# A change to a kernel

A Trainium2 kernel in raw Bass. Each change is traced through the code before it is run; then its result is given, and at the end why.

## The inputs

From the reference program:

~~~python
kernel_name = 'mk_gps_d1_gnn_r8_5834b6'
~~~

The reference program's inputs, by name, type and shape:

~~~text
x: float32 [6250, 256]
src: int32 [106250]
dst: int32 [106250]
L0_gnn_ln_w: float32 [256]
L0_gnn_ln_b: float32 [256]
L0_gnn_W1: float32 [256, 512]
L0_gnn_att_src1: float32 [8, 64]
L0_gnn_att_dst1: float32 [8, 64]
L0_gnn_b1: float32 [512]
L0_gnn_W2: float32 [512, 256]
L0_gnn_att_src2: float32 [1, 256]
L0_gnn_att_dst2: float32 [1, 256]
L0_gnn_b2: float32 [256]
L0_mix_t: float32 [4]
L0_mix_w_qkv: float32 [256, 384]
L0_mix_mem_kv: float32 [2, 4, 32, 4]
L0_mix_w_out: float32 [128, 256]
L0_mix_b_out: float32 [256]
L0_mix_g_out: float32 [256]
L0_mix_g_pre: float32 [256]
L0_ffn_gate_w: float32 [256, 8]
L0_ffn_gate_b: float32 [8]
L0_ffn_w1: float32 [8, 256, 1024]
L0_ffn_b1: float32 [8, 1024]
L0_ffn_w2: float32 [8, 1024, 256]
L0_ffn_b2: float32 [8, 256]
~~~

## The kernel

This version passes the check below. Parts that the changes do not touch are left out, as marked.

~~~python
from contextlib import ExitStack
import math
import concourse.bass as bass
from concourse import mybir
F32 = mybir.dt.float32
I32 = mybir.dt.int32
BF16 = mybir.dt.bfloat16
ALU = mybir.AluOpType
ACT = mybir.ActivationFunctionType
X = mybir.AxisListType.X
RMAX = bass.bass_isa.ReduceOp.max
IndexOn = bass.IndirectOffsetOnAxis
P = 128
N, D = 6250, 256
# ... lines 15 to 17 left out
E = 106250
GROUP = 2 * P
GROUPS = -(-E // GROUP)
CROSS = TILES - 1
STEPS = GROUPS + CROSS
# ... lines 23 to 30 stand in the diff
ROW1 = 2 * HALF
ROW2 = D + 2
# ... lines 33 to 39 left out
EXPERTS, FF = 8, 1024
# ... lines 41 to 45 left out
def tiles(eng, first, last, unroll):
    whole = (last - first) // unroll
    if whole > 1:
        with eng.Fori(0, whole) as i:
            for u in range(unroll):
                yield i * unroll + (first + u), (first + u) % unroll
    else:
        whole = 0
    for s in range(first + whole * unroll, last):
        yield s, s % unroll
def turns(eng, first, last, ring):
    whole = (last - first) // ring
    with eng.Fori(0, whole) as i:
        for u in range(ring):
            yield i * ring + (first + u), (first + u) % ring, i + (first + u) // ring
    for s in range(first + whole * ring, last):
        yield s, s % ring, s // ring
# ... lines 63 to 74 stand in the diff
    def at(self, base):
        self.base, self.n = base, 0
    def link(self, ins):
        self.n += 1
        ins.then_inc(self.sem, 1)
        self.eng.wait_ge(self.sem, self.base + self.n)
    def closed(self, per_step):
        assert self.n == per_step, self.n
def carver(arena):
    taken = [0]
    def place(name, shape):
        n = math.prod(shape[1:])
        part = arena[:, taken[0]:taken[0] + n]
# ... lines 88 to 95 left out
def gps_program(nc, x, src, dst, ln_w, ln_b, W1, att_s1, att_d1, b1, W2, att_s2, att_d2, b2,
# ... lines 97 to 99 left out
    with root:
# ... lines 101 to 111 left out
        def allocator(stack):
            def sb(name, shape, dt=F32):
                return stack.enter_context(nc.sbuf_tensor(name, shape, dt))
            def sem(name):
                taken.append(nc.alloc_semaphore(name=name))
# ... lines 117 to 119 left out
        PS = root.enter_context(nc.psum_tensor("PS", [P, 8, 512], F32))
# ... lines 121 to 125 left out
        SRC = sb("SRC", [P, SLOTS], I32)
        DST = sb("DST", [P, SLOTS])
        TK = sb("TK", [1, STEPS], I32)
# ... lines 129 to 145 left out
        weights = sb("weights", [P, 8 * FF + 2 * D + 2 * FF // P])
# ... lines 147 to 149 left out
        dev.update(c1=c1, c2=c2, w1=w1, w2=w2)
# ... lines 151 to 164 left out
def front(nc, allocator, dev):
    PS, ident, iota_row, ones, mean, rstd, unit, SRC, DST, TK, AD1 = (dev[k] for k in (
# ... lines 167 to 170 left out
    whole = TILES - 1
    with ExitStack() as st:
# ... lines 173 to 188 left out
        tile_i = sb("tile_i", [1, 2 * GROUPS], I32)
# ... lines 190 to 213 left out
        def _(sp):
# ... lines 215 to 223 left out
            sp.dma_start(xt[0:LAST, whole, :], x[whole * P:N, :]).then_inc(x_in[-1], 16)
# ... lines 225 to 229 left out
            sp.dma_start(SE[:, :, :], src.rearrange("(k p) n -> p k n", p=PG)).then_inc(edges_in, 16)
            sp.dma_start(DE[:, :, :], dst.rearrange("(k p) n -> p k n", p=PG)).then_inc(edges_in, 16)
# ... lines 232 to 237 left out
        def _(pool):
            pool.memset(xt[:, whole, :], 0.0).then_inc(blanked, 1)
# ... lines 240 to 289 left out
        def _(pe):
# ... lines 291 to 313 left out
            def across():
                pe.wait_ge(edge_copied, KT)
                for j, part in enumerate((SFV, DFV)):
                    pe.transpose(PS[:, 6, j * CROSS:(j + 1) * CROSS], part[:, :], ident[0:CROSS, 0:CROSS])
                pe.transpose(PS[0:1, 7, 0:CROSS], tile_v[:, :], ident[0:CROSS, 0:CROSS]).then_inc(edge_turned, 1)
# ... lines 319 to 327 left out
            for t in range(TILES):
# ... lines 329 to 331 left out
                if t == 5:
                    pe.wait_ge(tiles_ready, 1)
                    pe.matmul(PS[:, 6, :], ones[0:1, :], tile_f[:, 0:512], start=True, stop=True)
                    pe.matmul(PS[:, 7, 0:2 * GROUPS - 512], ones[0:1, :], tile_f[:, 512:], start=True, stop=True).then_inc(tiles_spread, 1)
# ... lines 336 to 342 left out
        def _(dve):
# ... lines 344 to 392 left out
            def ends():
# ... lines 394 to 400 stand in the diff
                                             ALU.is_le, ALU.add, accum_out=slot_f[:, :]))
# ... lines 402 to 408 left out
            def edges_to_float(k):
# ... lines 410 to 417 left out
                if k == KT - 1:
# ... lines 419 to 421 left out
                    edge_.link(dve.tensor_scalar(DFV[:, :], DFV[:, :], first_v[:, :], None, ALU.subtract))
# ... lines 423 to 437 stand in the diff
                    own_.link(dve.tensor_scalar(b1m[:, :], b1c[:, :], -1.0, None, ALU.add))
                own_.link(dve.tensor_tensor(prod[:, 0:D], W2A[:, k, 1:1 + D], att2[:, j, :], ALU.mult))
                at = j * (D + 1)
                own_.link(dve.tensor_reduce(W2A[:, k, at:at + 1], prod[:, 0:D], X, ALU.add))
# ... lines 442 to 499 left out
def rounds(t, u, ring=2):
# ... lines 501 to 503 left out
class Layer:
    def __init__(self, heads, row, wide, banks, logit_cols):
        self.heads = heads
        self.row = row
        self.wide = wide
        self.banks = banks
        self.logit_cols = logit_cols
LAYER1 = Layer(H1, ROW1, ROW1, 2, [256 + a * HALF + j for a in range(2) for j in range(4)])
LAYER2 = Layer(1, ROW2, D + 1, 1, [0])
def walk(nc, allocator, dev, layer, table, AD, ADM, SELF, ACC, arena=None):
    PS, ident, iota_row, ones, SRC, DST, TK = (dev[k] for k in (
# ... lines 515 to 517 left out
    B = 4
    NB = SLOTS // B
    RING = 6
    assert SLOTS % B == 0
    with ExitStack() as st:
# ... lines 523 to 526 left out
        S = place(tag + "S", [P, RING, B, P])
# ... lines 528 to 541 left out
        summed = sem(tag + "summed")
# ... lines 543 to 585 left out
        def tile_of(eng, k):
            return eng.value_load(TK[0:1, bass.ds(k, 1)], min_val=0, max_val=TILES - 1)
        def tiles_of(eng, n):
# ... lines 589 to 598 stand in the diff
            fetch(0, 0)
            for n in range(1, RING):
                fetch(n, n)
            pool.wait_ge(flag_ready, 1)
            with pool.If(pool.value_load(wide[0:1, 0:1], min_val=0, max_val=1) > 0):
                for s, _ in tiles(pool, 0, SLOTS, 1):
                    pool.wait_ge(xused, s + 1)
# ... lines 606 to 615 stand in the diff
                act.activation(idx[:, r, :], SRC[:, bass.ds(n * B, B)], ACT.Copy).then_inc(staged, 1)
            def copy_turned(n, r):
                act.wait_ge(turned, n + 1)
                if not isinstance(n, int) or n > 1:
# ... lines 620 to 628 left out
            def scale_last(n, r):
                if H == 8:
                    act.wait_ge(weighed, n + 1)
                    for h in range(H):
                        at, w = h // 4 * HALF + h % 4 * C1, h // 4 * HALF + 4 * C1 + h % 4
# ... lines 634 to 642 left out
            with act.If(act.value_load(wide[0:1, 0:1], min_val=0, max_val=1) > 0):
                act.activation(xidx[:, :], SRC[:, 0:1], ACT.Copy).then_inc(xstaged, 1)
                for s, _ in tiles(act, 1, SLOTS, 1):
                    act.wait_ge(xfetched, 16 * s)
                    act.activation(xidx[:, :], SRC[:, bass.ds(s, 1)], ACT.Copy).then_inc(xstaged, 1)
# ... lines 648 to 655 left out
            def step(n, r):
                scale_last(n + 1, (r + 1) % RING)
                weigh(n + 2, (r + 2) % RING)
                copy_turned(n + 3, (r + 3) % RING)
            for n, r, q in turns(act, 0, NB - RING, RING):
                act.wait_ge(fetched[r], filled(q))
                stage(n + RING, r)
                step(n, r)
            for n in range(NB - RING, NB - 3):
                step(n, n % RING)
            scale_last(NB - 2, (NB - 2) % RING)
            weigh(NB - 1, (NB - 1) % RING)
            scale_last(NB - 1, (NB - 1) % RING)
        @block.tensor
        def _(pe):
            def turn(n, r):
                pe.wait_ge(hot, n + 1)
                if not isinstance(n, int) or n > 1:
                    pe.wait_ge(st_ready, n - 1)
                out = PS[:, 4 + r % 2, :].bitcast(BF16)
                for b in range(B):
# ... lines 677 to 688 stand in the diff
                                             parts[:, i, bass.ds(at, 1), :].rearrange("p a b -> p (a b)"), start=i == 0, stop=i == 2)
                last.then_inc(spread, 1)
            def sum_up(n, r, k, j, slots):
                pe.wait_ge(scaled, 2 * n + slots[0] // 2 + 1)
                if H == 8 and B - 1 in slots:
                    pe.wait_ge(act_scaled, n + 1)
                if not isinstance(n, int) or k > 1:
                    pe.wait_ge(merged, k)
                for b in slots:
                    for a in range(layer.banks):
                        if H == 8:
                            lhsT, rhs = S[:, r, b, :], G[:, r, b, a * HALF:(a + 1) * HALF]
                        else:
# ... lines 702 to 712 stand in the diff
            pe.wait_ge(ext_ready, 1)
            pe.transpose(PS[0:2 * H, 6, 0:P], ext[:, :], ident[:, :]).then_inc(ext_turned, 1)
# ... lines 715 to 717 left out
            with pe.If(pe.value_load(wide[0:1, 0:1], min_val=0, max_val=1) > 0):
                for s, _ in tiles(pe, 0, SLOTS, 1):
# ... lines 720 to 724 left out
                    last.then_inc(spread_out, 1)
            pe.wait_ge(ident_ready, 1)
# ... lines 727 to 741 stand in the diff
        @block.vector
        def _(dve):
            def one_hot(n, r, slots=range(B)):
                for b in slots:
                    last = dve.tensor_scalar(S[:, r, b, :], iota_row[:, :], DST[:, bass.ds(n * B + b, 1)], None, ALU.is_equal)
                if B - 1 in slots:
# ... lines 748 to 770 left out
            def scale(n, r, j):
                dve.wait_ge(weighed, n + 1)
                for b in (2 * j, 2 * j + 1)[:1 if H == 8 and j == 1 else 2]:
# ... lines 774 to 777 left out
                    else:
                        last = dve.tensor_scalar(SW[:, r % 2, b, :], iota_row[:, :], DST[:, bass.ds(n * B + b, 1)],
                                                 PW[:, r, b, :], ALU.is_equal, ALU.mult)
                last.then_inc(scaled, 1)
            def merge(k, j):
                t = tile_of(dve, k)
                dve.wait_ge(summed, k + 1)
                dve.wait_ge(merged, k + 1)
                if H == 8:
                    acc = ACC[:, bass.ds(t, 1), :].rearrange("p t (a c) -> p (t a) c", a=2)
                    dve.tensor_tensor(acc, acc, PS[:, 2 * j:2 * j + 2, 0:HALF], ALU.add).then_inc(merged, 1)
# ... lines 789 to 800 stand in the diff
                           (lambda b: one_hot(n + 4, (r + 4) % RING, (b,))) if hots else lambda b: None)
# ... lines 802 to 822 left out
            with dve.If(dve.value_load(wide[0:1, 0:1], min_val=0, max_val=1) > 0):
# ... lines 824 to 827 left out
                def largest(k, slots):
                    t = dve.value_load(TK[0:1, bass.ds(k, 1)], min_val=0, max_val=TILES - 1)
                    xown_.at(1 + slots[0] * per)
                    for s in slots:
                        dve.wait_ge(xfetched, 16 * s + 16)
                        xown_.link(dve.tensor_scalar(XS[:, :], iota_row[:, :], DST[:, bass.ds(s, 1)], None, ALU.is_equal))
                        xown_.link(dve.tensor_scalar(off[:, :], XS[:, :], 1.0, BIG, ALU.subtract, ALU.mult))
                        for h, c in enumerate(layer.logit_cols):
                            xown_.link(dve.tensor_scalar(diag[:, h, :], ident[:, :], XG[:, c:c + 1], None, ALU.mult))
                        dve.sem_inc(xused, 1)
                        dve.sem_inc(cols, 1)
                        dve.wait_ge(spread_out, s + 1)
                        if H == 8:
                            xown_.link(dve.tensor_reduce(mxs[:, :].rearrange("p (a b) -> p a b", a=2),
                                                         PS[:, 0:2, :].rearrange("p a (b e) -> p a b e", b=4), X, ALU.max))
                        else:
                            xown_.link(dve.tensor_reduce(mxs[:, :], PS[:, 0, 0:P], X, ALU.max))
# ... lines 845 to 854 stand in the diff
            bound_.link(dve.tensor_tensor(XZ[:, :, :], AD[:, :, 0:H], AD[:, :, H:2 * H], ALU.add))
# ... lines 856 to 864 left out
            logits(0, 0, 0)
# ... lines 866 to 909 stand in the diff
    at = first
    for stage, (start, items, every, depth) in MIX.items():
        for n in places(eng, at, start, 6):
            yield n, None, None, 0
        body = start + items * every
        for lo, hi in ((start, min(start + depth, body + depth)), (start + depth, body), (max(body, start + depth), body + depth)):
            for n in places(eng, lo, hi, 6 * every):
                m = n.base - start
                yield n, stage, At(n.loop, n.step // every, m // every), m % every
        at = body + depth
    for n in places(eng, at, last, 6):
        yield n, None, None, 0
def walk2(nc, allocator, dev, table, AD, ADM, SELF, ACC, XR, rings):
    PS, ident, iota_row, ones, SRC, DST, TK = (dev[k] for k in (
# ... lines 924 to 926 left out
    B = 4
    NB = SLOTS // B
    RING = 6
# ... lines 930 to 932 left out
    with ExitStack() as st:
# ... lines 934 to 937 left out
        S = place("w1_S", [P, HOT, B, P // 2]).bitcast(BF16)
# ... lines 939 to 946 left out
        staged, hot, turned, st_ready, spread, z_ready, weighed, scaled, summed, merged, own, ident_ready, split, parts_ready, released = (
            sem("w1_" + n) for n in ("staged", "hot", "turned", "st_ready", "spread", "z_ready", "weighed", "scaled", "summed", "merged",
# ... lines 949 to 991 left out
        b_exp, b_turned, b_ek, b_used = (sem("b_" + n) for n in ("exp", "turned", "ek", "used"))
# ... lines 993 to 1000 left out
        def tiles_of(eng, n):
            return [tile_of(eng, k) for k, _, _ in steps_of(n)]
# ... lines 1003 to 1009 left out
        def _(sp):
# ... lines 1011 to 1032 left out
                a, b = 7 * c, min(7 * c + 7, TILES - 1)
                sp.dma_start(XR[:, a:b, 0:D], x[a * P:b * P, :].rearrange("(t p) n -> p t n", p=P)).then_inc(xc_in[c], 16)
# ... lines 1035 to 1044 stand in the diff
            fetch(0, 0)
            for n in range(1, RING):
                fetch(n, n)
            pool.wait_ge(flag_ready, 1)
            with pool.If(pool.value_load(wide[0:1, 0:1], min_val=0, max_val=1) > 0):
                for s, _ in tiles(pool, 0, SLOTS, 1):
                    pool.wait_ge(xused, s + 1)
# ... lines 1052 to 1061 stand in the diff
                act.activation(idx[:, r, :], SRC[:, bass.ds(n * B, B)], ACT.Copy).then_inc(staged, 1)
            def copy_turned(n, r):
                act.wait_ge(turned, n + 1)
                if not isinstance(n, int) or n > 1:
# ... lines 1066 to 1070 left out
            def keys(a):
                def normal(t):
                    if t.among(TILES):
                        if t.fixed and t.base == 0:
                            act.wait_ge(prepared, 1)
                        act.wait_ge(xa_in[t.slot(6)], t.round(6) * 16 + 16)
# ... lines 1077 to 1079 left out
                        act.activation(YA[:, t.slot(2), :], XA[:, t.slot(6), :], ACT.Identity, bias=column(nmu, t.n), scale=column(unit, t.n)).then_inc(a_y, 1)
                def copy(t):
                    if t.among(TILES):
# ... lines 1083 to 1085 left out
                        act.activation(YTA[:, t.slot(2), :, :], PS[:, 1, 0:2 * P].rearrange("p (k q) -> p k q", k=2), ACT.Copy).then_inc(a_yt, 1)
# ... lines 1087 to 1095 left out
            def context(a):
# ... lines 1097 to 1106 left out
                def copy(g):
                    if g.among(PAIRS):
# ... lines 1109 to 1112 left out
                        act.activation(EK[0:rows, g.slot(2), 0:j, :], PS[0:rows, 1, 0:j * P].rearrange("p (j c) -> p j c", j=j), ACT.Copy).then_inc(b_ek, 1)
# ... lines 1114 to 1171 left out
            with act.If(act.value_load(wide[0:1, 0:1], min_val=0, max_val=1) > 0):
                act.activation(xidx[:, :], SRC[:, 0:1], ACT.Copy).then_inc(xstaged, 1)
                for s, _ in tiles(act, 1, SLOTS, 1):
                    act.wait_ge(xfetched, 16 * s)
                    act.activation(xidx[:, :], SRC[:, bass.ds(s, 1)], ACT.Copy).then_inc(xstaged, 1)
# ... lines 1177 to 1183 left out
            def step(n, r):
                weigh(n + 2, (r + 2) % RING)
                copy_turned(n + 3, (r + 3) % RING)
            for b, mixing, a, phase in schedule(act, 0, NB - RING):
                n, r = b.n, b.slot(RING)
                act.wait_ge(fetched[r], b.round(RING) * (16 * B) + 16 * B)
# ... lines 1190 to 1194 left out
                step(n, r)
                if mixing == "queries":
                    queries(a, phase)
            for n in range(NB - RING, NB - 3):
                step(n, n % RING)
            weigh(NB - 1, (NB - 1) % RING)
        @block.tensor
        def _(pe):
            def turn(n, r, h):
                pe.wait_ge(hot, n + 1)
                if not isinstance(n, int) or n > 1:
                    pe.wait_ge(st_ready, n - 1)
                out = PS[:, 4 + r % 2, :].bitcast(BF16)
# ... lines 1208 to 1219 stand in the diff
                                             parts[:, i, bass.ds(at, 1), :].rearrange("p a b -> p (a b)"), start=i == 0, stop=i == 2)
                last.then_inc(spread, 1)
            def sum_up(n, r, k, j, slots):
                pe.wait_ge(scaled, 2 * n + slots[0] // 2 + 1)
                if not isinstance(n, int) or k > 1:
                    pe.wait_ge(merged, k)
                for b in slots:
                    last = pe.matmul(PS[:, 2 * j, 0:W], SW[:, r % 2, b, :], G[:, r, b, 1:1 + W], start=b == slots[0], stop=b == slots[-1])
# ... lines 1228 to 1237 stand in the diff
                        pe.wait_ge(prepared, 2)
                    keys(a)
                elif mixing == "context":
                    context(a)
                for step_ in mine[len(mine) // 2:]:
                    sum_up(n, r, *step_)
            def keys(a):
                def turn_y(t):
                    if t.among(TILES):
                        pe.wait_ge(a_y, t.n + 1)
                        if not t.fixed or t.base > 0:
                            pe.wait_ge(a_yt, t.n)
                        for k in range(2):
                            last = pe.transpose(PS[:, 1, k * P:(k + 1) * P], YA[:, t.slot(2), k * P:(k + 1) * P], ident[:, :])
# ... lines 1252 to 1296 left out
            def queries(a, phase):
                def turn_q(t):
                    if t.among(TILES):
                        pe.wait_ge(c_qn, t.n + 1)
                        pe.wait_ge(c_yt, min(t.n + 3, TILES) if t.fixed else t.n + 3)
                        if not t.fixed or t.base > 0:
                            pe.wait_ge(c_qt, t.n)
                        pe.transpose(PS[:, 1, 2 * P:3 * P], q[:, t.slot(2), :], ident[:, :]).then_inc(c_qturned, 1)
# ... lines 1305 to 1314 left out
                def product_o(t):
                    if t.among(TILES):
                        pe.wait_ge(c_qt, t.n + 1)
                        pe.wait_ge(c_exp, min(t.n + 3, TILES) if t.fixed else t.n + 3)
# ... lines 1319 to 1333 left out
                if phase == 1:
                    turn_q(a.back(3))
                    turn_y(a)
                    product_o(a.back(4))
                    product_q(a.back(1))
# ... lines 1339 to 1343 left out
            with pe.If(pe.value_load(wide[0:1, 0:1], min_val=0, max_val=1) > 0):
                for s, _ in tiles(pe, 0, SLOTS, 1):
# ... lines 1346 to 1348 left out
            pe.wait_ge(ident_ready, 1)
# ... lines 1350 to 1358 stand in the diff
                if mixing == "fold":
# ... lines 1360 to 1366 stand in the diff
        @block.vector
        def _(dve):
            mix_ = Chain(dve, mix_own)
            def one_hot(n, h, slots=range(B)):
                for b in slots:
                    last = dve.tensor_scalar(S[:, h, b, :], iota_row[:, :], DST[:, bass.ds(n * B + b, 1)], None, ALU.is_equal)
                if B - 1 in slots:
# ... lines 1374 to 1390 left out
            def scale(n, r, j):
                dve.wait_ge(weighed, n + 1)
                for b in (2 * j, 2 * j + 1):
                    last = dve.tensor_scalar(SW[:, r % 2, b, :], iota_row[:, :], DST[:, bass.ds(n * B + b, 1)],
                                             PW[:, r, b, :], ALU.is_equal, ALU.mult)
                last.then_inc(scaled, 1)
            def merge(k, j):
                t = tile_of(dve, k)
                dve.wait_ge(summed, k + 1)
                dve.wait_ge(merged, k + 1)
                acc = ACC[:, bass.ds(t, 1), :].rearrange("p t c -> p (t c)")
                dve.tensor_tensor(acc, acc, PS[:, 2 * j, 0:W], ALU.add).then_inc(merged, 1)
            def step(b, hots=True, more=True):
# ... lines 1404 to 1412 stand in the diff
                           (lambda c: one_hot(n + 4, (b.slot(HOT) + 4) % HOT, (c,))) if hots else lambda c: None)
# ... lines 1414 to 1454 left out
            def queries(a, phase):
                def largest(t):
                    if t.among(TILES):
                        dve.wait_ge(c_q, t.n + 1)
                        dve.tensor_reduce(nqm[:, t.slot(2), :], PS[:, 3, 0:QK].rearrange("p (h d) -> p h d", h=MH), X, ALU.max,
                                          negate=True).then_inc(c_max, 1)
# ... lines 1461 to 1468 left out
                def inverse(t):
                    if t.base % 6 == 0 and t.among(TILES):
                        w = min(6, TILES - t.base) if t.fixed else 6
                        at = ss[:, bass.ds(t.n, w)]
                        dve.wait_ge(c_root, t.round(6) + 1)
# ... lines 1474 to 1511 left out
            with dve.If(dve.value_load(wide[0:1, 0:1], min_val=0, max_val=1) > 0):
# ... lines 1513 to 1515 left out
                def largest(k, slots):
                    t = dve.value_load(TK[0:1, bass.ds(k, 1)], min_val=0, max_val=TILES - 1)
                    xown_.at(1 + slots[0] * 5)
                    for s in slots:
                        dve.wait_ge(xfetched, 16 * s + 16)
                        xown_.link(dve.tensor_scalar(XS[:, :], iota_row[:, :], DST[:, bass.ds(s, 1)], None, ALU.is_equal))
                        xown_.link(dve.tensor_scalar(off[:, :], XS[:, :], 1.0, BIG, ALU.subtract, ALU.mult))
                        xown_.link(dve.tensor_scalar(diag[:, :], ident[:, :], XG[:, 0:1], None, ALU.mult))
                        dve.sem_inc(xused, 1)
                        dve.sem_inc(cols, 1)
                        dve.wait_ge(spread_out, s + 1)
                        xown_.link(dve.tensor_reduce(mxs[:, :], PS[:, 0, 0:P], X, ALU.max))
# ... lines 1528 to 1537 stand in the diff
            bound_.link(dve.tensor_tensor(XZ[:, :, :], AD[:, :, 0:1], AD[:, :, 1:2], ALU.add))
            bound_.link(dve.scalar_tensor_tensor(XZ[:, :, :], XZ[:, :, :], SLOPE, XZ[:, :, :], ALU.mult, ALU.max))
# ... lines 1540 to 1569 left out
def between(nc, allocator, dev, ACC, SELF, AD2):
    PS, ident, table1, table2 = (dev[k] for k in ("PS", "ident", "table1", "table2"))
# ... lines 1572 to 1575 left out
    RING = 16
    with ExitStack() as st:
# ... lines 1578 to 1586 left out
        mine_scaled, mine_added, summed, q_ready = sem("mine_scaled"), sem("mine_added"), sem("f_summed"), sem("f_q_ready")
# ... lines 1588 to 1600 left out
        def _(sp):
            def fetch(t):
                sp.dma_start(HR[:, t % 4, :], table1[t * P:(t + 1) * P, :]).then_inc(mine_in[t % 4], 16)
# ... lines 1604 to 1631 left out
        def _(dve):
# ... lines 1633 to 1638 left out
            def sum_here(t):
                dve.wait_ge(mine_scaled, t + 1)
                o4 = by_head(HP[:, t % RING, :])
                dve.tensor_tensor(o4, o4, others(t), ALU.add).then_inc(summed, 1)
            def quotient(t):
                if on_vector(t):
                    dve.wait_ge(summed, t // 4 + 1)
# ... lines 1646 to 1685 left out
        def _(act):
# ... lines 1687 to 1704 left out
            for g in range(GR):
                mine = members(g)
# ... lines 1707 to 1715 left out
        def _(pe):
# ... lines 1717 to 1735 left out
            for g in range(GR):
                mine = members(g)
# ... lines 1738 to 1744 left out
def load_weights(sp, dev, e, u, done):
    def at(a):
        return a[bass.ds(e, 1)]
    sp.dma_start(dev["w1"][:, u, :, :], at(dev["ew1"]).rearrange("a (k p) f -> p (a k) f", p=P)).then_inc(done, 16)
    sp.dma_start(dev["c1"][:, u, :], at(dev["eb1"]).rearrange("a (k p) -> p (a k)", p=P)).then_inc(done, 16)
    sp.dma_start(dev["c2"][:, u, :], at(dev["eb2"]).rearrange("a n -> (a n)").partition_broadcast(P)).then_inc(done, 16)
    sp.dma_start(dev["w2"][:, u, :, :], at(dev["ew2"]).rearrange("a (k p) n -> p (a k) n", p=P)).then_inc(done, 16)
PARTS = (13, 18, 12, 6)
def deliver(nc, allocator, dev, ACC, SELF, XR, weights_in):
    PS, ident, ones, iota_row, table2, xbuf, out = (dev[k] for k in ("PS", "ident", "ones", "iota_row", "table2", "xbuf", "out"))
    AT = [sum(PARTS[:g]) for g in range(len(PARTS) + 1)]
# ... lines 1756 to 1758 left out
    with ExitStack() as st:
# ... lines 1760 to 1769 left out
        lmax, first, psum_, place, full = (sb(n, [P, TILES]) for n in ("lmax", "first", "psum_", "place", "full"))
# ... lines 1771 to 1781 left out
        summed, x1_ready, own, record = sem("r_summed"), sem("r_x1_ready"), sem("r_own"), sem("r_record")
        to_root, rooted, to_norm, loaded = sem("g_to_root"), sem("g_rooted"), sem("g_to_norm"), sem("g_loaded")
        xn_ready, turned, copied, lg_done, gate_sum = sem("xn_ready"), sem("g_turned"), sem("g_copied"), sem("lg_done"), sem("g_gate_sum")
        shifted, exped, hot, counted, put_ready, consts = (sem("t_" + n) for n in ("shifted", "exped", "hot", "counted", "put", "consts"))
# ... lines 1786 to 1788 left out
        def _(sp):
            def fetch(t, u):
                sp.dma_start(HR[:, u, :], table2[bass.ds(t * P, P), :]).then_inc(mine_in[u], 16)
# ... lines 1792 to 1795 left out
            for t, u in tiles(sp, 4, TILES, 4):
                sp.wait_ge(summed, t - 3)
# ... lines 1798 to 1820 left out
        def _(dve):
# ... lines 1822 to 1826 left out
            def total(t):
                dve.wait_ge(mine_in[t % 4], 16 * (t // 4) + 16)
                dve.scalar_tensor_tensor(ACC[:, t, 0:D], HR[:, t % 4, 1:D + 1], SELF[:, t, :], ACC[:, t, 0:D], ALU.mult, ALU.add).then_inc(summed, 1)
            def quotient(t):
                dve.wait_ge(summed, t + 1)
# ... lines 1832 to 1845 left out
            def choose(g):
# ... lines 1847 to 1872 left out
                dve.tensor_tensor(OH[:, s, :], all_(order[:, :]), each(first[:, s]), ALU.is_equal).then_inc(hot, 1)
# ... lines 1874 to 1930 left out
        def _(pe):
# ... lines 1932 to 1938 left out
            def product(t, g):
                at = (t - AT[g]) * EXPERTS
# ... lines 1941 to 1944 left out
            def count(g):
# ... lines 1946 to 1967 left out
def experts(nc, allocator, dev, weights_in):
    PS, ident, xbuf, out = (dev[k] for k in ("PS", "ident", "xbuf", "out"))
# ... lines 1970 to 1973 left out
    with ExitStack() as st:
# ... lines 1975 to 2062 left out
        def _(act):
            for e, u in tiles(act, 0, EXPERTS, 2):
                act.wait_ge(weights_in[u], (e - u) * 32 + 64)
                for c, (at, n) in enumerate(CH):
                    for f in range(KF):
                        act.wait_ge(up, 2 * KF * e + KF * c + f + 1)
                        act.activation(HT[:, f, at:at + n], PS[:, 2 + f % 2, 0:n], ACT.Relu, bias=c1[:, u, f:f + 1]).then_inc(relu, 1)
# ... lines 2070 to 2161 left out
~~~

## The check

Each version is built for the chip and then run in the instruction-level simulator with its race detector on. The run must end, and the outputs must be finite and agree with the reference within bounds. A version can fail by a data race, a semaphore race, a deadlock, NaN or inf, wrong values, a read of memory that it has not written, or a refusal by the build. The simulator fills memory that was never written with NaN and refuses most reads of bytes that still belong to an earlier tile.

## Change 1, to the kernel above

~~~diff
--- before.py
+++ after.py
@@ -23,8 +23,10 @@
 SLOTS = 2 * GROUPS + CROSS
 KT = 4
 PG = GROUPS // KT
-PAIRED = GROUPS // 2
-assert PG * KT == GROUPS and PG <= P and GROUPS % 2 == 0 and CROSS % 4 == 0
+VPB = CROSS // KT
+PAIRED, ALONE = PG // 2, VPB // 4
+BLOCK = PAIRED + ALONE
+assert PG * KT == GROUPS and PG <= P and PG % 2 == 0 and VPB * KT == CROSS and VPB % 4 == 0
 H1, C1 = 8, 64
 F1 = H1 * C1
 HALF = 4 * C1 + 4
@@ -63,12 +65,46 @@
 def ring4(eng):
     yield from ((t, t) for t in range(4))
     yield from tiles(eng, 4, TILES, 4)
-def steps_of(n):
-    if isinstance(n, int) and n >= PAIRED:
-        return [(GROUPS + 4 * (n - PAIRED) + b, b % 2, (b,)) for b in range(4)]
-    return [(2 * n + j, j, (2 * j, 2 * j + 1)) for j in range(2)]
-def sums_after(n):
-    return steps_of(n)[-1][0] + 1
+class At:
+    def __init__(self, loop, step, base):
+        self.loop, self.step, self.base = loop, step, base
+    @property
+    def fixed(self):
+        return self.loop is None
+    @property
+    def n(self):
+        return self.base if self.fixed else self.loop * self.step + self.base
+    def back(self, k):
+        return At(self.loop, self.step, self.base - k)
+    def slot(self, ring):
+        assert self.fixed or self.step % ring == 0
+        return self.base % ring
+    def round(self, ring):
+        assert self.fixed or self.step % ring == 0
+        return self.base // ring if self.fixed else self.loop * (self.step // ring) + self.base // ring
+    def among(self, count):
+        return not self.fixed or 0 <= self.base < count
+def places(eng, first, last, unroll):
+    turning = {c for k in range(KT) for c in (BLOCK * k + 1, BLOCK * k + PAIRED - 3)}
+    cuts = [first] + sorted(c for c in turning if first < c < last) + [last]
+    for lo, hi in zip(cuts, cuts[1:]):
+        whole = (hi - lo) // unroll
+        if whole > 1 and 1 <= lo % BLOCK and hi - 1 - lo // BLOCK * BLOCK < PAIRED - 3:
+            with eng.Fori(0, whole) as i:
+                for u in range(unroll):
+                    yield At(i, unroll, lo + u)
+            lo += whole * unroll
+        for n in range(lo, hi):
+            yield At(None, unroll, n)
+def steps_of(b):
+    b = At(None, 1, b) if isinstance(b, int) else b
+    k, i = divmod(b.base, BLOCK)
+    if i >= PAIRED:
+        assert b.fixed
+        return [((PG + VPB) * k + PG + 4 * (i - PAIRED) + v, v % 2, (v,)) for v in range(4)]
+    return [(2 * b.n + (PG + VPB - 2 * BLOCK) * k + j, j, (2 * j, 2 * j + 1)) for j in range(2)]
+def sums_after(b):
+    return steps_of(b)[-1][0] + 1
 class Chain:
     def __init__(self, eng, sem):
         self.eng, self.sem, self.base, self.n = eng, sem, 0, 0
@@ -394,7 +430,7 @@
                 dve.wait_ge(ends_in, 16)
                 edge_.link(dve.tensor_scalar(tile_i[:, :], last_i[:, :], 7, None, ALU.arith_shift_right))
                 dve.tensor_copy(tile_f[:, :], tile_i[:, :]).then_inc(tiles_ready, 1)
-                dve.tensor_copy(TK[:, 0:GROUPS], tile_i[:, :].rearrange("a (g h) -> a g h", h=2)[:, :, 0])
+                dve.tensor_copy(TK[:, :].rearrange("a (k s) -> a k s", k=KT)[:, :, 0:PG], tile_i[:, :].rearrange("a (k g h) -> a k g h", k=KT, h=2)[:, :, :, 0])
             def crossings():
                 dve.wait_ge(tiles_spread, 1)
                 edge_.link(dve.tensor_scalar(junk[:, :], PS[0:CROSS, 6:8, :].rearrange("p a b -> p (a b)")[:, 0:2 * GROUPS], lane[:, :], None,
@@ -423,15 +459,17 @@
                     dve.engine_nop().then_inc(edges_float, 1)
             def edge_rows(k):
                 dve.wait_ge(edge_turned, k + 1)
-                part = slice(2 * k * PG, 2 * (k + 1) * PG)
+                part = slice(4 * BLOCK * k, 4 * BLOCK * k + 2 * PG)
                 ps = PS[:, 6 + k % 2, 0:4 * PG].rearrange("p (a h k) -> p a h k", a=2, h=2)
                 dve.tensor_copy(SRC[:, part].rearrange("p (k h) -> p h k", h=2), ps[:, 0, :, :])
                 dve.tensor_copy(DST[:, part].rearrange("p (k h) -> p h k", h=2), ps[:, 1, :, :]).then_inc(edge_copied, 1)
             def across_rows():
                 dve.wait_ge(edge_turned, KT + 1)
-                dve.tensor_copy(SRC[:, 2 * GROUPS:], PS[:, 6, 0:CROSS])
-                dve.tensor_copy(DST[:, 2 * GROUPS:], PS[:, 6, CROSS:2 * CROSS])
-                dve.tensor_copy(TK[:, GROUPS:], PS[0:1, 7, 0:CROSS])
+                def by_block(a):
+                    return a.rearrange("p (k v) -> p k v", k=KT)
+                dve.tensor_copy(by_block(SRC[:, :])[:, :, 2 * PG:], by_block(PS[:, 6, 0:CROSS]))
+                dve.tensor_copy(by_block(DST[:, :])[:, :, 2 * PG:], by_block(PS[:, 6, CROSS:2 * CROSS]))
+                dve.tensor_copy(by_block(TK[:, :])[:, :, PG:], by_block(PS[0:1, 7, 0:CROSS]))
             def second(k, j):
                 if k == 0 and j == 0:
                     dve.wait_ge(w2_in, 4 * 16)
@@ -589,10 +627,10 @@
             return [tile_of(eng, k) for k, _, _ in steps_of(n)]
         @block.gpsimd
         def _(pool):
-            def fetch(n, r):
+            def fetch(n, r, before=None):
                 pool.wait_ge(staged, n + 1)
-                if not isinstance(n, int) or n >= RING:
-                    pool.wait_ge(summed, sums_after(n - RING))
+                if before is not None:
+                    pool.wait_ge(summed, sums_after(before))
                 pool.sem_inc(released, 1)
                 for b in range(B):
                     pool.indirect_dma_start(G[:, r, b, :], None, table, IndexOn(ap=idx[:, r, b:b + 1], axis=0)).then_inc(fetched[r], 16)
@@ -606,10 +644,8 @@
                     pool.wait_ge(xstaged, s + 1)
                     pool.sem_inc(xreleased, 1)
                     pool.indirect_dma_start(XG[:, :], None, table, IndexOn(ap=xidx[:, 0:1], axis=0)).then_inc(xfetched, 16)
-            for n, r in tiles(pool, RING, PAIRED, RING):
-                fetch(n, r)
-            for n in range(PAIRED, NB):
-                fetch(n, n % RING)
+            for b in places(pool, 0, NB - RING, RING):
+                fetch(b.n + RING, b.slot(RING), b)
         @block.scalar
         def _(act):
             def stage(n, r):
@@ -677,12 +713,13 @@
                     upper = S[:, r, b, :].bitcast(BF16).rearrange("p (q two) -> p q two", two=2)[:, :, 1]
                     last = pe.transpose(out[:, b * P:(b + 1) * P], upper, ident16[:, :])
                 last.then_inc(turned, 1)
-            def spread_nodes(n, r, t=None):
-                t = tiles_of(pe, n) if t is None else t
+            def spread_nodes(b_, t=None):
+                n, r = b_.n, b_.slot(RING)
+                t = tiles_of(pe, b_) if t is None else t
                 pe.wait_ge(st_ready, n + 1)
                 if not isinstance(n, int) or n > 1:
                     pe.wait_ge(z_ready, n - 1)
-                for (_, j, slots), at in zip(steps_of(n), t):
+                for (_, j, slots), at in zip(steps_of(b_), t):
                     for b in slots:
                         for i in range(3):
                             last = pe.matmul(PS[:, 6 + r % 2, b * 2 * H:(b + 1) * 2 * H], ST[:, r % 2, b, :],
@@ -702,11 +739,12 @@
                             lhsT, rhs = SW[:, r % 2, b, :], G[:, r, b, 1:1 + W]
                         last = pe.matmul(PS[:, 2 * j + a, 0:W // layer.banks], lhsT, rhs, start=b == slots[0], stop=b == slots[-1])
                 last.then_inc(summed, 1)
-            def step(n, r):
-                t, mine = tiles_of(pe, n + 2), steps_of(n)
+            def step(b):
+                n, r = b.n, b.slot(RING)
+                t, mine = tiles_of(pe, b.back(-2)), steps_of(b)
                 for step_ in mine[:len(mine) // 2]:
                     sum_up(n, r, *step_)
-                spread_nodes(n + 2, (r + 2) % RING, t)
+                spread_nodes(b.back(-2), t)
                 for step_ in mine[len(mine) // 2:]:
                     sum_up(n, r, *step_)
                 turn(n + 3, (r + 3) % RING)
@@ -727,15 +765,12 @@
             turn(0, 0)
             turn(1, 1)
             pe.wait_ge(parts_ready, 1)
-            spread_nodes(0, 0)
+            spread_nodes(At(None, RING, 0))
             turn(2, 2)
-            spread_nodes(1, 1)
-            step(0, 0)
-            for n, r in tiles(pe, 1, PAIRED - 2, RING):
-                step(n, r)
-            for n in range(PAIRED - 2, NB - 3):
-                step(n, n % RING)
-            spread_nodes(NB - 1, (NB - 1) % RING)
+            spread_nodes(At(None, RING, 1))
+            for b in places(pe, 0, NB - 3, RING):
+                step(b)
+            spread_nodes(At(None, RING, NB - 1))
             for n in range(NB - 3, NB):
                 for step_ in steps_of(n):
                     sum_up(n, n % RING, *step_)
@@ -789,12 +824,13 @@
                 else:
                     acc = ACC[:, bass.ds(t, 1), :].rearrange("p t c -> p (t c)")
                     dve.tensor_tensor(acc, acc, PS[:, 2 * j, 0:W], ALU.add).then_inc(merged, 1)
-            def step(n, r, q, hots=True, more=True):
+            def step(b, hots=True, more=True):
+                n, r, q = b.n, b.slot(RING), b.round(RING)
                 scale(n + 1, (r + 1) % RING, 0)
                 if not isinstance(n, int) or n > 0:
-                    merge(*steps_of(n - 1)[-1][:2])
+                    merge(*steps_of(b.back(1))[-1][:2])
                 scale(n + 1, (r + 1) % RING, 1)
-                for k, j, _ in steps_of(n)[:-1]:
+                for k, j, _ in steps_of(b)[:-1]:
                     merge(k, j)
                 if more:
                     logits(n + 2, (r + 2) % RING, q + (r + 2) // RING,
@@ -845,10 +881,11 @@
                         m = MX[:, bass.ds(t, 1), :].rearrange("p a b -> p (a b)")
                         xown_.link(dve.tensor_tensor(m, m, mxs[:, :], ALU.max))
                     xown_.closed(len(slots) * per)
-                for k, _ in tiles(dve, 0, GROUPS, 1):
-                    largest(k, (2 * k, 2 * k + 1))
-                for v, _ in tiles(dve, 0, CROSS, 1):
-                    largest(v + GROUPS, (v + 2 * GROUPS,))
+                for c in range(KT):
+                    for k, _ in tiles(dve, 0, PG, 1):
+                        largest(k + (PG + VPB) * c, (2 * k + 4 * BLOCK * c, 2 * k + 4 * BLOCK * c + 1))
+                    for v, _ in tiles(dve, 0, VPB, 1):
+                        largest(v + (PG + VPB) * c + PG, (v + 4 * BLOCK * c + 2 * PG,))
             bound_.link(dve.tensor_copy(ADM[:, :, 0:H], AD[:, :, H:2 * H]))
             bound_.link(dve.tensor_tensor(XZ[:, :, :], MX[:, :, :], AD[:, :, H:2 * H], ALU.add))
             bound_.link(dve.scalar_tensor_tensor(ADM[:, :, H:2 * H], XZ[:, :, :], SLOPE, XZ[:, :, :], ALU.mult, ALU.max))
@@ -866,44 +903,13 @@
             logits(1, 1, 0)
             scale(0, 0, 0)
             scale(0, 0, 1)
-            step(0, 0, 0)
-            for n, r, q in turns(dve, 1, PAIRED, RING):
-                step(n, r, q)
-            for n in range(PAIRED, NB - 4):
-                step(n, n % RING, n // RING)
+            for b in places(dve, 0, NB - 4, RING):
+                step(b)
             for n in (NB - 4, NB - 3):
-                step(n, n % RING, n // RING, hots=False)
-            step(NB - 2, (NB - 2) % RING, 0, more=False)
+                step(At(None, RING, n), hots=False)
+            step(At(None, RING, NB - 2), more=False)
             for k, j, _ in steps_of(NB - 2)[-1:] + steps_of(NB - 1):
                 merge(k, j)
-class At:
-    def __init__(self, loop, step, base):
-        self.loop, self.step, self.base = loop, step, base
-    @property
-    def fixed(self):
-        return self.loop is None
-    @property
-    def n(self):
-        return self.base if self.fixed else self.loop * self.step + self.base
-    def back(self, k):
-        return At(self.loop, self.step, self.base - k)
-    def slot(self, ring):
-        assert self.fixed or self.step % ring == 0
-        return self.base % ring
-    def round(self, ring):
-        assert self.fixed or self.step % ring == 0
-        return self.base // ring if self.fixed else self.loop * (self.step // ring) + self.base // ring
-    def among(self, count):
-        return not self.fixed or 0 <= self.base < count
-def places(eng, first, last, unroll):
-    whole = (last - first) // unroll
-    if whole > 1:
-        with eng.Fori(0, whole) as i:
-            for u in range(unroll):
-                yield At(i, unroll, first + u)
-        first += whole * unroll
-    for n in range(first, last):
-        yield At(None, unroll, n)
 MIX = {"prepare": (2, 0, 1, 3), "keys": (5, TILES, 1, 5), "context": (59, 2 * (TILES // 4), 1, 5), "fold": (88, 0, 1, 5),
        "queries": (94, TILES, 2, 22)}
 def schedule(eng, first, last):
@@ -1035,10 +1041,10 @@
             sp.dma_start(XR[0:LAST, TILES - 1, 0:D], x[(TILES - 1) * P:N, :]).then_inc(xc_in[6], 16)
         @block.gpsimd
         def _(pool):
-            def fetch(n, r):
+            def fetch(n, r, before=None):
                 pool.wait_ge(staged, n + 1)
-                if not isinstance(n, int) or n >= RING:
-                    pool.wait_ge(summed, sums_after(n - RING))
+                if before is not None:
+                    pool.wait_ge(summed, sums_after(before))
                 pool.sem_inc(released, 1)
                 for b in range(B):
                     pool.indirect_dma_start(G[:, r, b, :], None, table, IndexOn(ap=idx[:, r, b:b + 1], axis=0)).then_inc(fetched[r], 16)
@@ -1052,10 +1058,8 @@
                     pool.wait_ge(xstaged, s + 1)
                     pool.sem_inc(xreleased, 1)
                     pool.indirect_dma_start(XG[:, :], None, table, IndexOn(ap=xidx[:, 0:1], axis=0)).then_inc(xfetched, 16)
-            for n, r in tiles(pool, RING, PAIRED, RING):
-                fetch(n, r)
-            for n in range(PAIRED, NB):
-                fetch(n, n % RING)
+            for b in places(pool, 0, NB - RING, RING):
+                fetch(b.n + RING, b.slot(RING), b)
         @block.scalar
         def _(act):
             def stage(n, r):
@@ -1208,12 +1212,13 @@
                 for b in range(B):
                     last = pe.transpose(out[:, b * P:(b + 1) * P], S[:, h, b, :], ident16[:, :])
                 last.then_inc(turned, 1)
-            def spread_nodes(n, r, t=None):
-                t = tiles_of(pe, n) if t is None else t
+            def spread_nodes(b_, t=None):
+                n, r = b_.n, b_.slot(RING)
+                t = tiles_of(pe, b_) if t is None else t
                 pe.wait_ge(st_ready, n + 1)
                 if not isinstance(n, int) or n > 1:
                     pe.wait_ge(z_ready, n - 1)
-                for (_, j, slots), at in zip(steps_of(n), t):
+                for (_, j, slots), at in zip(steps_of(b_), t):
                     for b in slots:
                         for i in range(3):
                             last = pe.matmul(PS[:, 6 + r % 2, b * 2:(b + 1) * 2], ST[:, r % 2, b, :],
@@ -1228,10 +1233,10 @@
                 last.then_inc(summed, 1)
             def step(b, mixing=None, a=None):
                 n, r, h = b.n, b.slot(RING), b.slot(HOT)
-                t, mine = tiles_of(pe, n + 2), steps_of(n)
+                t, mine = tiles_of(pe, b.back(-2)), steps_of(b)
                 for step_ in mine[:len(mine) // 2]:
                     sum_up(n, r, *step_)
-                spread_nodes(n + 2, (r + 2) % RING, t)
+                spread_nodes(b.back(-2), t)
                 turn(n + 3, (r + 3) % RING, (h + 3) % HOT)
                 if mixing == "keys":
                     if a.fixed and a.base == 3:
@@ -1350,9 +1355,9 @@
             turn(0, 0, 0)
             turn(1, 1, 1)
             pe.wait_ge(parts_ready, 1)
-            spread_nodes(0, 0)
+            spread_nodes(At(None, RING, 0))
             turn(2, 2, 2)
-            spread_nodes(1, 1)
+            spread_nodes(At(None, RING, 1))
             step(At(None, RING, 0))
             for b, mixing, a, phase in schedule(pe, 1, NB - 3):
                 step(b, mixing, a)
@@ -1360,7 +1365,7 @@
                     fold(a.base)
                 elif mixing == "queries":
                     queries(a, phase)
-            spread_nodes(NB - 1, (NB - 1) % RING)
+            spread_nodes(At(None, RING, NB - 1))
             for n in range(NB - 3, NB):
                 for step_ in steps_of(n):
                     sum_up(n, n % RING, *step_)
@@ -1404,9 +1409,9 @@
                 n, r = b.n, b.slot(RING)
                 scale(n + 1, (r + 1) % RING, 0)
                 if not b.fixed or n > 0:
-                    merge(*steps_of(n - 1)[-1][:2])
+                    merge(*steps_of(b.back(1))[-1][:2])
                 scale(n + 1, (r + 1) % RING, 1)
-                for k, j, _ in steps_of(n)[:-1]:
+                for k, j, _ in steps_of(b)[:-1]:
                     merge(k, j)
                 if more:
                     logits(n + 2, (r + 2) % RING, b.back(-2).round(RING),
@@ -1528,10 +1533,11 @@
                         m = MX[:, bass.ds(t, 1), :].rearrange("p a b -> p (a b)")
                         xown_.link(dve.tensor_tensor(m, m, mxs[:, :], ALU.max))
                     xown_.closed(len(slots) * 5)
-                for k, _ in tiles(dve, 0, GROUPS, 1):
-                    largest(k, (2 * k, 2 * k + 1))
-                for v, _ in tiles(dve, 0, CROSS, 1):
-                    largest(v + GROUPS, (v + 2 * GROUPS,))
+                for c in range(KT):
+                    for k, _ in tiles(dve, 0, PG, 1):
+                        largest(k + (PG + VPB) * c, (2 * k + 4 * BLOCK * c, 2 * k + 4 * BLOCK * c + 1))
+                    for v, _ in tiles(dve, 0, VPB, 1):
+                        largest(v + (PG + VPB) * c + PG, (v + 4 * BLOCK * c + 2 * PG,))
             bound_.link(dve.tensor_copy(ADM[:, :, 0:1], AD[:, :, 1:2]))
             bound_.link(dve.tensor_tensor(XZ[:, :, :], MX[:, :, :], AD[:, :, 1:2], ALU.add))
             bound_.link(dve.scalar_tensor_tensor(ADM[:, :, 1:2], XZ[:, :, :], SLOPE, XZ[:, :, :], ALU.mult, ALU.max))
~~~

### Trace

1. Hunks in order, with GROUPS = 416, CROSS = 48, STEPS = 464, SLOTS = 880, PG = 104.
   - Constants: VPB = 12, PAIRED = 52, ALONE = 3, BLOCK = 55, with new asserts.
   - `At`, `places` move up and `steps_of`, `sums_after` are rewritten; steps are now laid out in four blocks.
   - `ends`, `edge_rows`, `across_rows`: new positions in TK, SRC and DST; reads of PS banks 6 and 7.
   - walk, Pool: `fetch` takes `before`; waits on `summed`.
   - walk, PE: `spread_nodes` and `step` take an `At`; loops run over `places`.
   - walk, DVE: `step(b)`, `largest` in block order, loops over `places`.
   - walk2: the same edits; `schedule` is unchanged but now draws from the new `places`.

2. Constants. PG * KT = 416, PG is even, 12 * 4 = 48, and 12 % 4 = 0, so the asserts hold. 4 * BLOCK = 220 slots per block, times 4 is 880 = SLOTS. PG + VPB = 116 steps per block, times 4 is 464 = STEPS. NB = 880 / 4 = 220 = 4 * 55.

3. Are all TK, SRC and DST cells written? `TK[:, :]` as (k s) is [1,4,116]; columns 0:104 take [1,4,104] from `tile_i` viewed as k=4, g=104, h=2. `across_rows` fills 104:116, 12 columns from `PS[0:1, 7, 0:48]`. SRC part k is 220k to 220k+208, the same width as 4*PG/2. The tail 208:220 of each block takes [P,4,12] from bank 6. The writes are disjoint and cover everything. They are strided VectorE copies with at most one PSUM input, at 4-byte elements; legal. PE still waits `edge_copied >= KT` before reusing bank 6.

4. Does `steps_of` agree with those positions? n=0 gives steps 0,1. n=51 gives 102,103. n=52 gives 104..107 with slots 208..211, and n=54 gives 112..115. n=55: k=1, 2*55+6 = 116, slots 220..223, the first of block 1. n=165: 330+18 = 348 = 3*116. n=219: 348+104+8+3 = 463. Steps are contiguous in order, so `sums_after` stays the count of sums. Index j equals step parity everywhere, because 6k, 116k and 104 are even; banks 2j keep alternating.

5. Can a loop straddle a boundary? Cuts are 1, 49, 56, 104, 111, 159, 166, 214. Segment [1,49) has whole = 8 and covers exactly 48; [49,56) is fixed. In the loop, base 1..6 plus 6*loop reaches 48. `back(-2)` reaches 50, still below 52; `back(1)` starts at 0. For [56,104), `back(1)` of base 56 is 55, in block 1. For the fixed part, n=50 looks ahead to 52 (four loads) and n=53 to 55. With last = 214, 217 or 216 the tails are fixed. Slot and round come from base and a step that is a multiple of 6, so they match n % 6 and n // 6.

6. Pool reuse of G. `fetch(b.n + RING, b.slot(RING), b)` waits `summed >= sums_after(b)`. For b=54 that is 116, after which all four sums of n=54 are complete; fetch 60 then writes slot 0, last read by n=54. The first six fetches pass `before=None` and need no reuse wait. The last is b=213, fetch 219. Closed.

7. PSUM sums and ACC at the new alone-to-paired seam. `sum_up` for step k waits `merged >= k`, while `merge` k waits `merged >= k + 1`, so the bank of step k-2 is merged first. At step 116 the wait covers merge 114, which used bank 0. ACC read-after-write on VectorE keeps its semaphore wait. Addition and max over a tile do not need step order beyond fp32 rounding.

8. SW reuse. `scale(n + 1, ..., 0)` writes slots 0,1 of SW[(n+1)%2], read by the sums of n-1. Those of slots 0,1 are merged in step n-1 for both shapes (one merge if paired, three if alone). Slots 2,3 follow the last merge of n-1. At n=55, n-1=54 had merges 112..114 done, and 115 comes before `scale(..., 1)`. Closed.

9. `largest`: slots run 2k+220c, then 220c+208+v, that is 0..879 without a gap. `xown_.at(1 + slots[0] * per)`, `xfetched` at 16s+16 and `spread_out` at s+1 stay in the order Pool and PE count. The TK index k+116c matches step 3.

10. Do the `schedule` phases survive the cuts? Keys middle (10,54) becomes [10,49) with six loop turns to 45, and the rest fixed. Context middle (64,83) lies in block 1. Queries middle (116,192) becomes [116,159) with three turns of 12, then fixed, then [166,192) with two turns to 189. There m = 72, so a runs 36..47, phase intact. `inverse` in a loop uses w=6 at most at 36, inside 49. `turn_q(a.back(3))` waits `c_yt` at most 47. Empty ranges such as (5,2) yield nothing. No loop has an `among` value out of range in the printed helpers.

11. Can single steps inside a mixing phase deadlock? Alone steps 52..54 now fall in "keys" (5..58), 107..109 and 162..164 in "queries". For queries PE calls `queries(a, phase)` after `step`, so all sums of n are issued before it. For keys, PE runs `keys(a)` between the halves: sums v=0,1, spread, turn, keys, sums v=2,3. DVE in step n merges v=0,1,2 before its later work, so it waits for a sum behind `keys(a)`. Such a cycle needs PE keys at n to wait, directly or through ACT, on what DVE does behind those merges.

12. Printed part of that: `turn_y` waits `a_y` and `a_yt`, both from ACT. ACT reaches index n after `weigh(n + 1)`, which rests on DVE logits of step n-1, free of the sums of n. The rest of PE `keys` and the DVE side are left out, as is the ACT call order, so this stays a risk and not a finding.

13. Other cycles at n=52: `spread_nodes` 54 needs `st_ready` 55, from a copy ACT makes in step 51, and `z_ready` 53, from logits 52 in DVE step 50. Sum v=2 needs merge v=0, which DVE does after `scale` 53, needing `weighed` 54 from ACT step 51. Nothing waits forward.

14. Weighing: positions, counts, parity, loop bounds and chain bases agree at every seam. The riskiest new access is the G refill and bank reuse around the alone steps, closed by `pool.wait_ge(summed, sums_after(before))` and the `merged` wait. The remaining danger is the deadlock possibility of step 11 in unprinted keys code. A pass is the forecast.

Verdict before the run: it passes the check (chance of passing: 74 in 100).

### Result

The version passed the check. It also gave the right result on a Trainium2 chip.

## Why change 1 passed

A near version failed with a data race:

~~~text
RaceCondition: Single-core race (core 0)
READ(weights) without proper synchronization with prior op WRITE(weights) that updates w1_fetched2 to 80, but this READ only waited on w1_fetched2 >= 64 since its last clear or decrement (16 increments before that are not counted). The prior op is SDMA packets on SWDGE queue 0 (qPoolDynamic) engines 0,1,2,3,4,5,6,7,8,9,10,11,12,13,14,15 (#914 on engine 0).
[cut]
~~~

From that version to this one:

~~~diff
--- before.py
+++ after.py
@@ -86,5 +86,6 @@
         return not self.fixed or 0 <= self.base < count
 def places(eng, first, last, unroll):
-    cuts = sorted({first, last} | {c for k in range(KT) for c in (BLOCK * k + PAIRED - 3, BLOCK * (k + 1) + 1) if first < c < last})
+    turning = {c for k in range(KT) for c in (BLOCK * k + 1, BLOCK * k + PAIRED - 3)}
+    cuts = [first] + sorted(c for c in turning if first < c < last) + [last]
     for lo, hi in zip(cuts, cuts[1:]):
         whole = (hi - lo) // unroll
~~~

The rule comes from the code: `places` must yield nothing when `first` exceeds `last`. `schedule` makes such calls. "prepare" is `(2, 0, 1, 3)`, so its middle range `(start + depth, body)` is (5, 2); "fold" gives (93, 88).

The passing line, `cuts = [first] + sorted(...) + [last]`, keeps the pair as 5, 2. Then `whole` is -1 and `range(5, 2)` is empty. The near version sorted `first` and `last` together with the turning points. That turns (5, 2) into 2, 5, so steps 2, 3 and 4 are issued twice in walk2.

The message fits. `fetched[r]` is awaited at round * 64 + 64. A repeated step 2 uses slot 2 in round 0 and asks only for 64. By then the sums of the first step 2 can release `fetch(8)`, whose first gather into slot 2 raises `w1_fetched2` to 80. The repeated read meets that write. The likely pair is this gather and a reader of the old slot 2; the message names neither the reading engine nor the step. The repeat of "fold" would wait for far more than 64, so it is not this report.

Elsewhere the block layout holds: n=54 ends at step 115, n=55 starts at 116, and the refill waits `summed >= 116`. The added cut at 1 lets [1,49) loop; without it the segment from 0 would be unrolled, with the same steps.

The trace in hindsight. The forecast was right. The deciding line is in step 10: "Empty ranges such as (5,2) yield nothing". It is true of the new `cuts`, and it is exactly what the near version broke, though the step gave it one sentence and did not run the cuts by hand. Steps 4 to 6 closed the block seams and the refill of G. Steps 11 and 12 rested on left-out lines, the rest of PE `keys`, the DVE side and the ACT call order; the passing run settles that doubt, since no deadlock arose at steps 52 to 54. Step 14 named the G refill as the riskiest access, which is the kind of access the near version raced on.

To carry over. When a loop-range helper is rewritten to cut at extra points, run it on every caller's empty and reversed ranges: sorting the end points together can turn a reversed range into repeated steps whose semaphore waits are already met.
